# A change to a kernel

A Trainium2 kernel in Tile for eight cores. Each change is traced through the code before it is run; then its result is given, and at the end why.

## The inputs

From the reference program:

~~~python
kernel_name = 'mk_seq_postln_d2_jaxref_r8_ff1b58'
~~~

The reference program's inputs, by name, type and shape, before any split over the cores:

~~~text
L0_attn_x: bfloat16 [2, 512, 512]
L0_attn_wq: bfloat16 [512, 4096]
L0_attn_wk: bfloat16 [512, 1024]
L0_attn_wv: bfloat16 [512, 1024]
L0_attn_wo: bfloat16 [4096, 512]
L0_ffn_w1: bfloat16 [1792, 512]
L0_ffn_mean_w1: bfloat16 [1792, 512]
L0_ffn_w2: bfloat16 [512, 1792]
L0_ffn_mean_w2: bfloat16 [512, 1792]
L0_ffn_w3: bfloat16 [1792, 512]
L0_ffn_mean_w3: bfloat16 [1792, 512]
L1_attn_Wq: bfloat16 [512, 512]
L1_attn_Wk: bfloat16 [128, 512]
L1_attn_Wv: bfloat16 [128, 512]
L1_attn_Wo: bfloat16 [512, 512]
L1_ffn_Wg: bfloat16 [1376, 512]
L1_ffn_Wu: bfloat16 [1376, 512]
L1_ffn_Wd: bfloat16 [512, 1376]
L1_ffn_ag: bfloat16 [1376]
L1_ffn_au: bfloat16 [1376]
L1_ffn_ad: bfloat16 [512]
~~~

## The kernel

This version passes the check below.

~~~python
import math
import ml_dtypes
import numpy as np
import concourse.bass as bass
from concourse import mybir
from concourse.kernels.custom_comms import mesh
BF = mybir.dt.bfloat16
F32 = mybir.dt.float32
I32 = mybir.dt.int32
U8 = mybir.dt.uint32
ALU = mybir.AluOpType
AF = mybir.ActivationFunctionType
AX = mybir.AxisListType
DEBUG = False
DUMPS = []
A8 = ("core_a", "core_b", "hbm")
GROUPS = [list(range(8))]
NPASS = 4
NEG = -1e30
LAG = 4
WARM0, WARM1 = 6, 16
FILL_AT = (4, 8, 11)
def input_shard_spec():
    return {
        "L0_attn_wq": (None, A8),
        "L0_attn_wk": (None, A8),
        "L0_attn_wv": (None, A8),
        "L0_ffn_w1": (A8, None),
        "L0_ffn_mean_w1": (A8, None),
        "L0_ffn_w2": (None, A8),
        "L0_ffn_mean_w2": (None, A8),
        "L0_ffn_w3": (A8, None),
        "L0_ffn_mean_w3": (A8, None),
        "L1_attn_Wq": (A8, None),
        "L1_attn_Wk": (A8, None),
        "L1_attn_Wv": (A8, None),
        "L1_attn_Wo": (A8, None),
        "L1_ffn_Wg": (A8, None),
        "L1_ffn_Wu": (A8, None),
        "L1_ffn_Wd": (None, A8),
        "L1_ffn_ag": (A8,),
        "L1_ffn_au": (A8,),
    }
def _normal_quantile(p):
    from statistics import NormalDist
    nd = NormalDist()
    return np.vectorize(nd.inv_cdf)(p)
def _tables():
    p = np.arange(128)[:, None]
    c = np.arange(128)[None, :]
    ident = (p == c).astype(np.float32)
    prev = np.where(c > p, 0.0, NEG)
    own = np.where(c <= p, 0.0, NEG)
    m256 = np.concatenate([prev, own], 1)
    mask = np.concatenate([m256, m256], 1)
    rot = np.zeros((128, 128), np.float32)
    for d in range(64):
        rot[d + 64, d] = -1.0
        rot[d, d + 64] = 1.0
    inv = 10000.0 ** (-np.arange(64) / 64.0)
    ang = np.arange(512)[None, :] * np.concatenate([inv, inv])[:, None]
    maskT = np.where(p > c, NEG, 0.0)
    triT = (p <= c).astype(np.float32)
    kadd = np.broadcast_to(64.0 * np.arange(1, 4)[None, :, None], (128, 3, 4)).reshape(128, 12)
    bt = np.concatenate([ident, mask, rot, np.cos(ang), np.sin(ang), maskT, triT, kadd, -ident], 1)
    bt = bt.astype(ml_dtypes.bfloat16)
    inv1 = 1.0 / 10000.0 ** (np.arange(0, 16, 2) / 16.0)
    pos = (np.arange(4)[None, :, None] * 128 + np.arange(128)[:, None, None])
    a1 = pos * inv1[None, None, :]
    cos1 = np.concatenate([np.cos(a1), np.cos(a1)], -1)
    sin1 = np.concatenate([-np.sin(a1), np.sin(a1)], -1)
    cos1 = np.concatenate([cos1, cos1], 1).reshape(128, 128)
    sin1 = np.concatenate([sin1, sin1], 1).reshape(128, 128)
    q = np.arange(128)[:, None] + 128 * np.arange(1, 4)[None, :]
    n = (q + 1).astype(np.float64)
    z = _normal_quantile(np.clip(1 - 123.5 / n, 0.01, 0.99))
    g = math.sqrt(2 * math.pi) * np.exp(z * z / 2) / n
    npre = np.broadcast_to(128.0 * np.arange(2, 5)[None, :], (128, 3))
    def ex(a):
        a = np.broadcast_to(a[:, None, :, None], (128, 2, 3, 4))
        return a.reshape(128, 24)
    ft = [cos1, sin1, ex(z), ex(g), ex(1.0 / npre), ex(np.sqrt(npre) * 1.1), ex(n), np.broadcast_to(np.arange(1, 25)[None, :], (128, 24))]
    return bt, np.concatenate(ft, 1).astype(np.float32)
def kernel(tc, ins, outs):
    nc = tc.nc
    V, S, P, T = nc.vector, nc.scalar, nc.gpsimd, nc.tensor
    bt_np, ft_np = _tables()
    bt_d = nc.inline_tensor(bt_np, name="tab_bf")
    ft_d = nc.inline_tensor(ft_np, name="tab_f32")
    def dump(name, ap, dt=F32):
        if not DEBUG:
            return
        d = nc.dram_tensor("dbg_" + name, list(ap.shape), ap.dtype)
        nc.sync.dma_start(out=d[:], in_=ap)
        DUMPS.append("dbg_" + name)
    def allgather(out_ap, in_ap):
        mesh.tile_mesh_allgather_device(tc, out_ap, in_ap, "R p f -> S p R f", replica_groups=GROUPS)
    def alltoall(out_ap, in_ap):
        mesh.tile_mesh_alltoall_device(tc, out_ap, in_ap, replica_groups=GROUPS)
    keep = tc.alloc_tile_pool(name="keep", bufs=1)
    bt = keep.tile([128, bt_np.shape[1]], BF, name="bt")
    ft = keep.tile([128, ft_np.shape[1]], F32, name="ft")
    o = 0
    ident = bt[:, 0:128]
    mask0 = bt[:, 128:640]
    rotm = bt[:, 640:768]
    cos0 = bt[:, 768:1280]
    sin0 = bt[:, 1280:1792]
    maskT = bt[:, 1792:1920]
    triT = bt[:, 1920:2048]
    kadd_b = bt[:, 2048:2060]
    negI = bt[:, 2060:2188]
    cos1 = ft[:, 0:128].rearrange("p (r d) -> p r d", r=8)
    sin1 = ft[:, 128:256].rearrange("p (r d) -> p r d", r=8)
    f24 = [ft[:, 256 + 24 * i:256 + 24 * (i + 1)] for i in range(6)]
    z_t, g_t, invn_t, bnd_t, nrow_t, cnt_t = f24
    iota8 = cnt_t[:, 0:8]
    ones_f = keep.tile([128, 128], F32, name="ones_f")
    V.memset(ones_f[:], 1.0)
    cvec = keep.tile([128, 2], BF, name="cvec")
    V.memset(cvec[:, 0:1], 1.0)
    V.memset(cvec[:, 1:2], 0.5)
    mhalf = keep.tile([128, 1], F32, name="mhalf")
    V.memset(mhalf[:], -0.5)
    xres = keep.tile([128, 512], BF, name="xres")
    allB = keep.tile([128, 8, 4, 160], BF, name="allB")
    mineC = keep.tile([128, 2, 4, 172], BF, name="mineC")
    mineD = keep.tile([86, 2, 512], BF, name="mineD")
    lnp = tc.alloc_tile_pool(name="lnp", bufs=1)
    def layernorm(ysrc, res, nm, want_f32=True):
        s = lnp.tile([128, 512], F32, name=nm + "s", tag="lns")
        V.tensor_tensor(out=s[:], in0=ysrc, in1=res, op=ALU.add)
        st = lnp.tile([128, 6], F32, name=nm + "st", tag="lnst")
        V.bn_stats(out=st[:], in_=s[:])
        mv = lnp.tile([128, 2], F32, name=nm + "mv", tag="lnmv")
        V.bn_aggr(out=mv[:], in_=st[:])
        ve = lnp.tile([128, 1], F32, name=nm + "ve", tag="lnve")
        V.tensor_scalar(out=ve[:], in0=mv[:, 1:2], scalar1=1e-5, scalar2=None, op0=ALU.add)
        rs = lnp.tile([128, 1], F32, name=nm + "rs", tag="lnrs")
        P.tensor_tensor(out=rs[:], in0=ve[:], in1=mhalf[:], op=ALU.pow)
        xb = lnp.tile([128, 512], BF, name=nm + "xb", tag="xb", bufs=2)
        V.tensor_scalar(out=xb[:], in0=s[:], scalar1=mv[:, 0:1], scalar2=rs[:], op0=ALU.subtract, op1=ALU.mult)
        xf = None
        if want_f32:
            xf = lnp.tile([128, 512], F32, name=nm + "xf", tag="xf", bufs=2)
            V.tensor_scalar(out=xf[:], in0=s[:], scalar1=mv[:, 0:1], scalar2=rs[:], op0=ALU.subtract, op1=ALU.mult)
        return xb, xf
    L0 = tc.alloc_tile_pool(name="l0", bufs=1)
    allA = [L0.tile([128, 8, 4, 224], BF, name=f"allA{i}") for i in range(2)]
    allW2 = L0.tile([112, 8, 2, 512], BF, name="allW2")
    L0w = tc.alloc_tile_pool(name="l0w", bufs=2)
    psA = tc.alloc_tile_pool(name="psA", bufs=6, space=bass.MemoryType.PSUM)
    psT = tc.alloc_tile_pool(name="psT", bufs=2, space=bass.MemoryType.PSUM)
    def pa(nm):
        return psA.tile([128, 512], F32, name=nm, tag="A")
    def pt(nm):
        return psT.tile([128, 1024], BF, name=nm, tag="T")
    def transpose(out, in_):
        n = in_.shape[0]
        T.transpose(out, in_, ident[:n, :n])
    wsrc = L0w.tile([128, 512], BF, name="wsrc", tag="raw")
    V.memset(wsrc[:], 0.0)
    wps = pa("warm0")
    for i in range(WARM0):
        T.matmul(wps[:], lhsT=wsrc[:, 0:128], rhs=wsrc[:], start=True, stop=True)
    x_in = ins["L0_attn_x"]
    x_sb = L0.tile([128, 8, 512], BF, name="x_sb", tag="xo1")
    nc.sync.dma_start(out=bt[:, 0:128], in_=bt_d[:, 0:128])
    nc.sync.dma_start(out=x_sb[:, 0:4, :], in_=x_in[0].rearrange("(j p) h -> p j h", p=128))
    wk = L0.tile([128, 4, 128], BF, name="wk")
    nc.sync.dma_start(out=wk[:], in_=ins["L0_attn_wk"][:].rearrange("(a p) n -> p a n", p=128))
    wq = L0.tile([128, 4, 512], BF, name="wq")
    nc.sync.dma_start(out=wq[:], in_=ins["L0_attn_wq"][:].rearrange("(a p) n -> p a n", p=128))
    nc.sync.dma_start(out=bt[:, 128:], in_=bt_d[:, 128:])
    wv = L0.tile([128, 4, 128], BF, name="wv")
    nc.sync.dma_start(out=wv[:], in_=ins["L0_attn_wv"][:].rearrange("(a p) n -> p a n", p=128))
    nc.sync.dma_start(out=x_sb[:, 4:8, :], in_=x_in[1].rearrange("(j p) h -> p j h", p=128))
    wraw = []
    for nm in ("w1", "w3"):
        pair = []
        for pre in ("L0_ffn_", "L0_ffn_mean_"):
            t = L0.tile([112, 2, 512], BF, name=pre + nm)
            nc.sync.dma_start(out=t[:], in_=ins[pre + nm][:].rearrange("(c p) h -> p c h", p=112))
            pair.append(t[:].rearrange("p c h -> p (c h)"))
        wraw.append(pair)
    pair = []
    for pre in ("L0_ffn_", "L0_ffn_mean_"):
        t = L0.tile([128, 4, 224], BF, name=pre + "w2")
        nc.sync.dma_start(out=t[:], in_=ins[pre + "w2"][:].rearrange("(a p) i -> p a i", p=128))
        pair.append(t[:].rearrange("p a i -> p (a i)"))
    wraw.append(pair)
    w1qkv = L0.tile([96, 512], BF, name="w1qkv")
    nc.sync.dma_start(out=w1qkv[0:64, :], in_=ins["L1_attn_Wq"][:])
    nc.sync.dma_start(out=w1qkv[64:80, :], in_=ins["L1_attn_Wk"][:])
    nc.sync.dma_start(out=w1qkv[80:96, :], in_=ins["L1_attn_Wv"][:])
    w1o = L0.tile([64, 512], BF, name="w1o")
    nc.sync.dma_start(out=w1o[:], in_=ins["L1_attn_Wo"][:])
    pid = nc.sync.partition_id()
    nc.sync.dma_start(out=xres[:], in_=x_in[:].rearrange("b s h -> (b s) h")[bass.ds(pid * 128, 128), :])
    wo = L0.tile([128, 32, 512], BF, name="wo")
    for c in range(4):
        nc.sync.dma_start(out=wo[:, 8 * c:8 * c + 8, :],
                          in_=ins["L0_attn_wo"][1024 * c:1024 * c + 1024, :].rearrange("(a p) n -> p a n", p=128))
    gu = []
    for wn, an in (("L1_ffn_Wg", "L1_ffn_ag"), ("L1_ffn_Wu", "L1_ffn_au")):
        t = L0.tile([86, 2, 512], BF, name=wn)
        nc.sync.dma_start(out=t[:], in_=ins[wn][:].rearrange("(c p) h -> p c h", p=86))
        a = L0.tile([86, 2], BF, name=an)
        nc.sync.dma_start(out=a[:], in_=ins[an][:].rearrange("(c p) -> p c", p=86))
        gu.append((t, a))
    wd = L0.tile([128, 4, 172], BF, name="wd")
    nc.sync.dma_start(out=wd[:], in_=ins["L1_ffn_Wd"][:].rearrange("(a p) i -> p a i", p=128))
    ad = L0.tile([128, 4], BF, name="ad")
    nc.sync.dma_start(out=ad[:], in_=ins["L1_ffn_ad"][:].rearrange("(a p) -> p a", p=128))
    nc.sync.dma_start(out=ft[:], in_=ft_d[:])
    xT = L0.tile([128, 4, 1024], BF, name="xT")
    def x_transpose(b):
        for kp in range(2):
            t = pt(f"xtp{b}{kp}")
            for kk in range(2):
                for j in range(4):
                    transpose(t[:, kk * 512 + j * 128:kk * 512 + j * 128 + 128],
                              x_sb[:, 4 * b + j, (2 * kp + kk) * 128:(2 * kp + kk) * 128 + 128])
            dst = xT[:, 2 * kp:2 * kp + 2, 512 * b:512 * b + 512]
            src = t[:].rearrange("p (k t) -> p k t", k=2)
            if kp == 0:
                S.copy(out=dst, in_=src)
            else:
                V.tensor_copy(out=dst, in_=src)
    qT = [[L0.tile([128, 512], BF, name=f"qT{h}{b}") for b in range(2)] for h in range(4)]
    kT = [L0.tile([128, 512], BF, name=f"kT{b}") for b in range(2)]
    vS = [L0.tile([128, 4, 128], BF, name=f"vS{b}") for b in range(2)]
    def proj_rope(w_ap, b, dst, nm):
        acc = pa("qa" + nm)
        for kc in range(4):
            T.matmul(acc[:], lhsT=w_ap[:, kc, :], rhs=xT[:, kc, 512 * b:512 * b + 512], start=kc == 0, stop=kc == 3)
        raw = L0w.tile([128, 512], BF, name="raw" + nm, tag="raw")
        S.copy(out=raw[:], in_=acc[:])
        r = pa("qr" + nm)
        T.matmul(r[:], lhsT=rotm, rhs=raw[:], start=True, stop=True)
        t1 = L0w.tile([128, 512], BF, name="t1" + nm, tag="t1")
        P.tensor_tensor(out=t1[:], in0=raw[:], in1=cos0, op=ALU.mult)
        t2 = L0w.tile([128, 512], BF, name="t2" + nm, tag="t2")
        V.tensor_tensor(out=t2[:], in0=r[:], in1=sin0, op=ALU.mult)
        V.tensor_tensor(out=dst, in0=t1[:], in1=t2[:], op=ALU.add)
    def proj_k(b):
        proj_rope(wk[:], b, kT[b][:], f"k{b}")
    def proj_q(b, h):
        proj_rope(wq[:, :, 128 * h:128 * h + 128], b, qT[h][b][:], f"q{b}{h}")
    def proj_v(b):
        acc = pa(f"v{b}")
        for j in range(4):
            for kc in range(4):
                T.matmul(acc[:, 128 * j:128 * j + 128], lhsT=xT[:, kc, (4 * b + j) * 128:(4 * b + j) * 128 + 128],
                         rhs=wv[:, kc, :], start=kc == 0, stop=kc == 3)
        S.copy(out=vS[b][:], in_=acc[:].rearrange("p (j d) -> p j d", j=4))
    oT = [L0.tile([128, 8, 256], BF, name=f"oT{i}") for i in range(2)]
    sm = 128.0 ** -0.5
    def unit_a(u):
        hp, blk = u // 8, u % 8
        b, j = blk // 4, blk % 4
        w0 = 128 if j == 0 else 0
        W = 256 - w0
        k0 = max(j - 1, 0) * 128
        pP = L0w.tile([128, 2, 256], BF, name=f"pP{u}", tag="pP")
        st = L0w.tile([128, 8], F32, name=f"st{u}", tag="st")
        s = pa(f"s{u}")
        s2 = s[:].rearrange("p (h k) -> p h k", h=2)[:, :, w0:256]
        m2 = mask0.rearrange("p (h k) -> p h k", h=2)[:, :, w0:256]
        T.matmul(s2, lhsT=ident, rhs=m2, start=True, stop=False)
        for hh in range(2):
            T.matmul(s2[:, hh, :], lhsT=qT[2 * hp + hh][b][:, j * 128:j * 128 + 128],
                     rhs=kT[b][:, k0:k0 + W], start=False, stop=hh == 1)
        V.reduce_max(out=st[:, 0:2], in_=s2, axis=AX.X)
        V.tensor_scalar(out=st[:, 2:4], in0=st[:, 0:2], scalar1=-sm, scalar2=None, op0=ALU.mult)
        for hh in range(2):
            S.activation(out=pP[:, hh, 0:W], in_=s2[:, hh, :], func=AF.Exp, scale=sm,
                         bias=st[:, 2 + hh:3 + hh], accum_out=st[:, 4 + hh:5 + hh])
        return pP, st
    def unit_b(u, ctx):
        pP, st = ctx
        hp, blk = u // 8, u % 8
        b, j = blk // 4, blk % 4
        W = 128 if j == 0 else 256
        kb0 = max(j - 1, 0)
        V.reciprocal(out=st[:, 6:8], in_=st[:, 4:6])
        for hh in range(2):
            V.tensor_scalar(out=pP[:, hh, 0:W], in0=pP[:, hh, 0:W], scalar1=st[:, 6 + hh:7 + hh], scalar2=None, op0=ALU.mult)
        nkb = W // 128
        t = pt(f"pt{u}")
        for hh in range(2):
            for kb in range(nkb):
                i = kb * 2 + hh
                transpose(t[:, i * 128:i * 128 + 128], pP[:, hh, kb * 128:kb * 128 + 128])
        pTs = L0w.tile([128, 2, 256], BF, name=f"pTs{u}", tag="pTs")
        S.copy(out=pTs[:, 0:nkb, :], in_=t[:, 0:nkb * 256].rearrange("p (k t) -> p k t", k=nkb))
        oacc = pa(f"o{u}")
        for kb in range(nkb):
            T.matmul(oacc[:, 0:256], lhsT=vS[b][:, kb0 + kb, :], rhs=pTs[:, kb, :], start=kb == 0, stop=kb == nkb - 1)
        V.tensor_copy(out=oT[hp][:, blk, :], in_=oacc[:, 0:256])
    part = keep.tile([128, 4], F32, name="part")
    V.memset(part[:], 0.0)
    def prep_diff(i):
        w, m = wraw[i]
        P.tensor_tensor(out=w, in0=w, in1=m, op=ALU.subtract)
    def prep_abs(i):
        w, m = wraw[i]
        np_, nf = w.shape
        junk = L0w.tile([128, 1024], BF, name=f"junk{i}", tag="junk", bufs=1)
        S.activation(out=junk[:np_, :nf], in_=w, func=AF.Abs, accum_out=part[:np_, i:i + 1])
        S.activation(out=w, in_=w, func=AF.Sign)
    coef = keep.tile([128, 4], F32, name="coef")
    def prep_coef():
        parts = keep.tile([128, 8, 4], F32, name="parts")
        allgather(parts[:], part[:])
        psum_ = keep.tile([128, 4], F32, name="psum_")
        V.reduce_sum(out=psum_[:], in_=parts[:].rearrange("p r f -> p f r"), axis=AX.X)
        cp = pa("cps")
        T.matmul(cp[:, 0:4], lhsT=ones_f[:], rhs=psum_[:], start=True, stop=True)
        V.tensor_scalar(out=coef[:], in0=cp[:, 0:4], scalar1=1.0 / (1792 * 512), scalar2=None, op0=ALU.mult)
    mineA = [L0.tile([128, 4, 224], BF, name=f"mineA{i}") for i in range(2)]
    def prep_a(i):
        w, m = wraw[i]
        wb = w.rearrange("p (c h) -> p c h", c=2)
        V.scalar_tensor_tensor(out=w, in0=w, scalar=coef[:112, i:i + 1], in1=m, op0=ALU.mult, op1=ALU.add)
        t = pt(f"wbt{i}")
        tv = t[:, 0:896].rearrange("p (k c) -> p k c", k=4)
        for c in range(2):
            for kc in range(4):
                transpose(tv[:, kc, c * 112:c * 112 + 112], wb[:, c, kc * 128:kc * 128 + 128])
        S.copy(out=mineA[i][:], in_=tv)
        allgather(allA[i][:].rearrange("p r k c -> p r (k c)"), mineA[i][:].rearrange("p k c -> p (k c)"))
    mineW2 = L0.tile([112, 2, 512], BF, name="mineW2")
    def prep_w2():
        w, m = wraw[2]
        w2b = w.rearrange("p (a i) -> p a i", a=4)
        V.scalar_tensor_tensor(out=w, in0=w, scalar=coef[:, 2:3], in1=m, op0=ALU.mult, op1=ALU.add)
        t = pt("w2bt")
        tv = t[:112, :].rearrange("p (c h) -> p c h", c=2)
        for c in range(2):
            for a in range(4):
                transpose(tv[:, c, a * 128:a * 128 + 128], w2b[:, a, c * 112:c * 112 + 112])
        S.copy(out=mineW2[:], in_=tv)
        allgather(allW2[:].rearrange("p r c h -> p r (c h)"), mineW2[:].rearrange("p c h -> p (c h)"))
    mineB = L0.tile([128, 4, 160], BF, name="mineB")
    def prep_b():
        t = pt("wB")
        tv = t[:, 0:640].rearrange("p (k c) -> p k c", k=4)
        for kc in range(4):
            transpose(tv[:, kc, 0:96], w1qkv[:, kc * 128:kc * 128 + 128])
            transpose(tv[:, kc, 96:160], w1o[:, kc * 128:kc * 128 + 128])
        V.tensor_copy(out=mineB[:], in_=tv)
        allgather(allB[:].rearrange("p r k c -> p r (k c)"), mineB[:].rearrange("p k c -> p (k c)"))
    def prep_c(i):
        w, a = gu[i]
        af = L0.tile([86, 2], F32, name=f"af{i}")
        P.tensor_copy(out=af[:], in_=a[:])
        for c in range(2):
            P.tensor_scalar(out=w[:, c, :], in0=w[:, c, :], scalar1=af[:, c:c + 1], scalar2=None, op0=ALU.mult)
        t = pt(f"wC{i}")
        tv = t[:, 0:688].rearrange("p (k c) -> p k c", k=4)
        for c in range(2):
            for kc in range(4):
                transpose(tv[:, kc, c * 86:c * 86 + 86], w[:, c, kc * 128:kc * 128 + 128])
        S.copy(out=mineC[:, i], in_=tv)
    def prep_d():
        adf = L0.tile([128, 4], F32, name="adf")
        P.tensor_copy(out=adf[:], in_=ad[:])
        for a in range(4):
            P.tensor_scalar(out=wd[:, a, :], in0=wd[:, a, :], scalar1=adf[:, a:a + 1], scalar2=None, op0=ALU.mult)
        t = pt("wD")
        tv = t[:86, :].rearrange("p (c h) -> p c h", c=2)
        for c in range(2):
            for a in range(4):
                transpose(tv[:, c, a * 128:a * 128 + 128], wd[:, a, c * 86:c * 86 + 86])
        V.tensor_copy(out=mineD[:], in_=tv)
    x_transpose(0)
    proj_k(0)
    proj_q(0, 0)
    proj_q(0, 1)
    proj_v(0)
    fillers = {
        0: [lambda: x_transpose(1), lambda: prep_diff(0)],
        1: [lambda: proj_k(1), lambda: proj_q(1, 0), lambda: prep_diff(1), lambda: prep_diff(2)],
        2: [lambda: proj_q(1, 1), lambda: proj_v(1), lambda: prep_abs(0), lambda: prep_abs(1)],
        3: [lambda: prep_abs(2), prep_coef],
        4: [lambda: proj_q(0, 2), lambda: prep_a(0)],
        5: [lambda: proj_q(0, 3), lambda: prep_a(1)],
        6: [lambda: proj_q(1, 2), prep_w2],
        7: [lambda: proj_q(1, 3), prep_b],
    }
    oR = L0.tile([128, 2, 8, 256], BF, name="oR", tag="xo1")
    ctxs = {}
    DEPTH = 2
    for u in range(DEPTH):
        ctxs[u] = unit_a(u)
    for u in range(16):
        for f in fillers.get(u, []):
            f()
        if u + DEPTH < 16:
            ctxs[u + DEPTH] = unit_a(u + DEPTH)
        unit_b(u, ctxs.pop(u))
        if u == 7:
            alltoall(oR[:, 0], oT[0][:])
    alltoall(oR[:, 1], oT[1][:])
    L0w.release()
    L0w = tc.alloc_tile_pool(name="l0f", bufs=1)
    y = pa("y0")
    for hp in range(2):
        for R in range(8):
            for hh in range(2):
                T.matmul(y[:], lhsT=oR[:, hp, R, 128 * hh:128 * hh + 128], rhs=wo[:, 4 * R + 2 * hp + hh, :],
                         start=hp == 0 and R == 0 and hh == 0, stop=hp == 1 and R == 7 and hh == 1)
    x1b, x1f = layernorm(y[:], xres[:], "x1")
    dump("x1", x1f[:])
    def rowT(xb, nm, pool):
        t = pt("xt" + nm)
        for kc in range(4):
            transpose(t[:, kc * 128:kc * 128 + 128], xb[:, kc * 128:kc * 128 + 128])
        xt = pool.tile([128, 4, 128], BF, name="xt" + nm, tag="xt")
        V.tensor_copy(out=xt[:], in_=t[:, 0:512].rearrange("p (k t) -> p k t", k=4))
        return xt
    def ffn(xt, GU, DN, pc, nm, pool):
        hT = pool.tile([128, 16, 128], BF, name="hT" + nm, tag="hT")
        for g4 in range(4):
            pg = []
            for i in range(2):
                acc = pa(f"f{nm}{g4}{i}")
                for c4 in range(4):
                    R, c = (g4 * 4 + c4) // 2, (g4 * 4 + c4) % 2
                    for kc in range(4):
                        T.matmul(acc[:pc, c4 * 128:c4 * 128 + 128], lhsT=GU(i)[:, R, kc, c * pc:c * pc + pc],
                                 rhs=xt[:, kc, :], start=kc == 0, stop=kc == 3)
                pg.append(acc)
            th = pool.tile([128, 512], BF, name=f"th{nm}{g4}", tag="th")
            S.activation(out=th[:pc, :], in_=pg[0][:pc, :], func=AF.Tanh, scale=0.5)
            a = pool.tile([128, 512], F32, name=f"a{nm}{g4}", tag="ffa")
            V.scalar_tensor_tensor(out=a[:pc, :], in0=th[:pc, :], scalar=1.0, in1=pg[0][:pc, :], op0=ALU.add, op1=ALU.mult)
            V.scalar_tensor_tensor(out=hT[:pc, 4 * g4:4 * g4 + 4, :].rearrange("p c t -> p (c t)"), in0=a[:pc, :],
                                   scalar=0.5, in1=pg[1][:pc, :], op0=ALU.mult, op1=ALU.mult)
        yy = pa("y" + nm)
        for ch in range(16):
            T.matmul(yy[:], lhsT=hT[:pc, ch, :], rhs=DN[:, ch // 2, ch % 2, :], start=ch == 0, stop=ch == 15)
        return yy
    xt1 = rowT(x1b, "1", L0w)
    y = ffn(xt1, lambda i: allA[i], allW2, 112, "f0", L0w)
    x2b, x2f = layernorm(y[:], x1f[:], "x2")
    dump("x2", x2f[:])
    prep_c(0)
    prep_c(1)
    prep_d()
    xt2 = rowT(x2b, "2", L0w)
    L1s = keep
    qkvs = L1s.tile([128, 8, 96], BF, name="qkvs")
    for half in range(2):
        acc = pa(f"qkv{half}")
        av = acc[:, 0:384].rearrange("p (r c) -> p r c", r=4)
        for kc in range(4):
            T.matmul(av, lhsT=xt2[:, kc, :], rhs=allB[:, 4 * half:4 * half + 4, kc, 0:96], start=kc == 0, stop=kc == 3)
        if half == 0:
            S.copy(out=qkvs[:, 0:4, :], in_=av)
        else:
            V.tensor_copy(out=qkvs[:, 4:8, :], in_=av)
    qkv = L1s.tile([128, 8, 96], BF, name="qkv")
    alltoall(qkv[:], qkvs[:])
    psT.release()
    psA.release()
    L0w.release()
    L0.release()
    L1 = tc.alloc_tile_pool(name="l1", bufs=1)
    L1w = tc.alloc_tile_pool(name="l1w", bufs=2)
    L1m = tc.alloc_tile_pool(name="l1m", bufs=14)
    psD = tc.alloc_tile_pool(name="psD", bufs=6, space=bass.MemoryType.PSUM)
    psC = tc.alloc_tile_pool(name="psC", bufs=2, space=bass.MemoryType.PSUM)
    def pD(nm):
        return psD.tile([128, 512], F32, name=nm, tag="D")
    def pC(nm):
        return psC.tile([128, 512], F32, name=nm, tag="C")
    allC = L1.tile([128, 8, 2, 4, 172], BF, name="allC")
    allD = L1.tile([86, 8, 2, 512], BF, name="allD")
    qaT = L1.tile([128, 8, 4, 32], BF, name="qaT")
    qaM = L1.tile([128, 8, 4, 32], BF, name="qaM")
    ka = L1.tile([128, 8, 4, 32], BF, name="ka")
    vA = L1.tile([128, 8, 17], BF, name="vA")
    P.memset(qaT[:], 0.0)
    P.memset(qaM[:], 0.0)
    P.memset(ka[:], 0.0)
    P.memset(ka[:, :, :, 16:18], -1.0)
    P.memset(vA[:], 1.0)
    zer = L1.tile([128, 272], BF, name="zer")
    P.memset(zer[:], 0.0)
    X = qkv[:, :, 0:80].rearrange("p r (h d) -> p r h d", h=5)
    cb = cos1.unsqueeze(2).to_broadcast([128, 8, 5, 16])
    sb_lo = sin1[:, :, 0:8].unsqueeze(2).to_broadcast([128, 8, 5, 8])
    sb_hi = sin1[:, :, 8:16].unsqueeze(2).to_broadcast([128, 8, 5, 8])
    r1 = L1.tile([128, 8, 5, 16], F32, name="r1")
    r2 = L1.tile([128, 8, 5, 16], F32, name="r2")
    V.tensor_tensor(out=r1[:], in0=X, in1=cb, op=ALU.mult)
    P.tensor_tensor(out=r2[:, :, :, 0:8], in0=X[:, :, :, 8:16], in1=sb_lo, op=ALU.mult)
    V.tensor_tensor(out=r2[:, :, :, 8:16], in0=X[:, :, :, 0:8], in1=sb_hi, op=ALU.mult)
    V.tensor_tensor(out=qaM[:, :, :, 0:16], in0=r1[:, :, 0:4, :], in1=r2[:, :, 0:4, :], op=ALU.add)
    V.tensor_tensor(out=ka[:, :, :, 0:16], in0=r1[:, :, 4:5, :].to_broadcast([128, 8, 4, 16]),
                    in1=r2[:, :, 4:5, :].to_broadcast([128, 8, 4, 16]), op=ALU.add)
    P.tensor_copy(out=qaT[:, :, :, 0:16], in_=qaM[:, :, :, 0:16])
    P.tensor_copy(out=vA[:, :, 0:16], in_=qkv[:, :, 80:96])
    vH = L1.tile([128, 8, 17], BF, name="vH")
    P.tensor_scalar(out=vH[:], in0=vA[:], scalar1=0.5, scalar2=None, op0=ALU.mult)
    def tr_blocks(src, blks, nm, dst, eng):
        t = psD.tile([128, 1024], BF, name=nm, tag="D")
        n = len(blks)
        for i, bl in enumerate(blks):
            T.transpose(t[:, i * 128:i * 128 + 128], src[:, bl].rearrange("p h d -> p (h d)"), ident)
        if eng is S:
            S.copy(out=dst, in_=t[:, 0:n * 128])
        else:
            V.tensor_copy(out=dst, in_=t[:, 0:n * 128])
    kT1 = L1.tile([128, 1024], BF, name="kT1")
    qT0 = L1.tile([128, 1024], BF, name="qT0")
    tr_blocks(ka, range(8), "tk", kT1[:], S)
    tr_blocks(qaM, range(8), "tq", qT0[:], V)
    gps = pC("gps")
    gv = gps[:, 0:102].rearrange("p (g d) -> p g d", g=6)
    for b in range(2):
        for j in range(1, 4):
            for kb in range(j + 1):
                T.matmul(gv[:, b * 3 + j - 1, :], lhsT=ka[:, 4 * b + kb].rearrange("p h d -> p (h d)"),
                         rhs=ka[:, 4 * b + kb, 0, 0:17], start=kb == 0, stop=kb == j)
    gs = L1.tile([128, 6, 17], BF, name="gs")
    V.tensor_copy(out=gs[:], in_=gv)
    us = L1.tile([128, 6, 4, 17], F32, name="us")
    for h in range(4):
        u = pD(f"u{h}")
        for bj in range(6):
            blk = (bj // 3) * 4 + bj % 3 + 1
            T.matmul(u[:, 17 * bj:17 * bj + 17], lhsT=qT0[32 * h:32 * h + 32, blk * 128:blk * 128 + 128],
                     rhs=gs[32 * h:32 * h + 32, bj, :], start=True, stop=True, tile_position=(32 * h, 0))
        uv = u[:, 0:102].rearrange("p (g d) -> p g d", g=6)
        if h % 2 == 0:
            V.tensor_copy(out=us[:, :, h, :], in_=uv)
        else:
            S.copy(out=us[:, :, h, :], in_=uv)
    warm = psC.tile([128, 512], F32, name="warm1", tag="C")
    for i in range(WARM1):
        T.matmul(warm[:], lhsT=ident, rhs=qT0[:, 0:512], start=True, stop=True)
    pr = L1.tile([128, 6, 4, 16], F32, name="pr")
    for b in range(2):
        V.tensor_tensor(out=pr[:, 3 * b:3 * b + 3], in0=us[:, 3 * b:3 * b + 3, :, 0:16],
                        in1=qaM[:, 4 * b + 1:4 * b + 4, :, 0:16], op=ALU.mult)
    st1 = L1.tile([128, 10, 24], F32, name="st1")
    m2, mean, var, tmp, sd, y0, gg, bd = [st1[:, i, :] for i in range(8)]
    V.reduce_sum(out=m2, in_=pr[:].rearrange("p g h d -> p (g h) d"), axis=AX.X)
    V.scalar_tensor_tensor(out=mean, in0=us[:, :, :, 16].rearrange("p g h -> p (g h)"), scalar=-1.0, in1=invn_t,
                           op0=ALU.mult, op1=ALU.mult)
    V.tensor_tensor(out=var, in0=m2, in1=invn_t, op=ALU.mult)
    V.tensor_tensor(out=tmp, in0=mean, in1=mean, op=ALU.mult)
    V.tensor_tensor(out=var, in0=var, in1=tmp, op=ALU.subtract)
    V.tensor_scalar(out=var, in0=var, scalar1=1e-20, scalar2=None, op0=ALU.max)
    yi = L1.tile([128, 24], I32, name="yi")
    V.tensor_scalar(out=yi[:], in0=var.bitcast(I32), scalar1=1, scalar2=None, op0=ALU.logical_shift_right)
    V.tensor_scalar(out=yi[:], in0=yi[:], scalar1=-1.0, scalar2=1597463007.0, op0=ALU.mult, op1=ALU.add)
    V.tensor_tensor(out=sd, in0=var, in1=yi[:].bitcast(F32), op=ALU.mult)
    W4 = [L1.tile([128, 4, 12], F32, name=f"W4{b}") for b in range(2)]
    V4 = [L1.tile([128, 4, 12], F32, name=f"V4{b}") for b in range(2)]
    G4 = [L1.tile([128, 4, 12], U8, name=f"G4{b}") for b in range(2)]
    N4 = [L1.tile([128, 4, 12], F32, name=f"N4{b}") for b in range(2)]
    V.tensor_tensor(out=tmp, in0=sd, in1=z_t, op=ALU.mult)
    qTt = [L1.tile([128, 384], BF, name=f"qTt{b}") for b in range(2)]
    def bc2(ap):
        return ap.unsqueeze(1).to_broadcast([128, 2, 12])
    def set_t(b, x_ap, y_ap):
        v4 = V4[b][:].rearrange("p (a s) c -> p a s c", s=2)
        hi = qaT[:, 4 * b + 1:4 * b + 4, :, 16]
        lo = qaT[:, 4 * b + 1:4 * b + 4, :, 17]
        x3 = x_ap.rearrange("p (j h) -> p j h", j=3)
        y3 = y_ap.rearrange("p (j h) -> p j h", j=3)
        V.tensor_tensor(out=hi, in0=x3, in1=y3, op=ALU.add)
        V.tensor_tensor(out=v4[:, :, 0, :], in0=bc2(x_ap), in1=bc2(y_ap), op=ALU.add)
        V.tensor_tensor(out=lo, in0=V4[b][:, 0, :].rearrange("p (j h) -> p j h", j=3), in1=hi, op=ALU.subtract)
    for b in range(2):
        c12 = slice(12 * b, 12 * b + 12)
        set_t(b, tmp[:, c12], mean[:, c12])
    V.tensor_tensor(out=gg, in0=sd, in1=g_t, op=ALU.mult)
    V.scalar_tensor_tensor(out=bd, in0=mean, scalar=-1.0, in1=mean, op0=ALU.mult, op1=ALU.max)
    V.tensor_tensor(out=bd, in0=bd, in1=sd, op=ALU.add)
    V.tensor_tensor(out=bd, in0=bd, in1=bnd_t, op=ALU.mult)
    for b in range(2):
        c12 = slice(12 * b, 12 * b + 12)
        P.tensor_copy(out=W4[b][:, 0, :], in_=bd[:, c12])
        P.tensor_copy(out=W4[b][:, 1, :], in_=nrow_t[:, c12])
        P.tensor_scalar(out=W4[b][:, 2, :], in0=bd[:, c12], scalar1=-1.0, scalar2=None, op0=ALU.mult)
        P.memset(W4[b][:, 3, :], 0.0)
    one_c, half_c = cvec[:, 0:1], cvec[:, 1:2]
    def kblk(b, h, kb):
        return kT1[32 * h:32 * h + 32, (4 * b + kb) * 128:(4 * b + kb) * 128 + 128]
    PARTS = (((0, 0, 1, 4), ), ((0, 1, 2, 4), (256, 2, 3, 4)), ((0, 1, 1, 2), (128, 2, 2, 3), (256, 3, 3, 4)))
    def tile_blocks(ti):
        return [(off + 128 * (j - j0), kb, j) for kb_, (off, kb, j0, j1) in enumerate(PARTS[ti]) for j in range(j0, j1)]
    def scores(D, ti, b, h, rows, r0, diag, late=False):
        for off, kb, j0, j1 in PARTS[ti]:
            if r0 == 0 and ti == 0:
                j0 = 0
            T.matmul(D[:, off:off + (j1 - j0) * 128], lhsT=kblk(b, h, kb),
                     rhs=rows[32 * h:32 * h + 32, (j0 - r0) * 128:(j1 - r0) * 128],
                     start=True, stop=not diag, tile_position=(32 * h, 0))
            if diag and not late:
                T.matmul(D[:, off:off + 128], lhsT=ident, rhs=maskT, start=False, stop=True)
    def threshold_rows(b, nm):
        tr_blocks(qaT, range(4 * b + 1, 4 * b + 4), nm, qTt[b][:], S)
    TILES = [(0, 0), (0, 1), (2, 2), (0, 3), (1, 0), (2, 1), (0, 2), (1, 3), (2, 0), (1, 1), (1, 2), (2, 3)]
    tri3 = triT.unsqueeze(1).to_broadcast([128, 3, 128])
    def on_act(ti, h):
        return ti < 2
    def update(b, ps, cnt):
        w4, v4, g4, n4 = W4[b], V4[b], G4[b], N4[b]
        c2 = bc2(cnt[:, 0:12])
        V.tensor_copy(out=v4[:].rearrange("p (a s) c -> p a s c", s=2)[:, :, 1, :], in_=c2)
        V.tensor_scalar(out=g4[:, 1:3, :], in0=c2, scalar1=128.5, scalar2=None, op0=ALU.is_ge)
        V.tensor_scalar(out=g4[:, 0:4:3, :], in0=c2, scalar1=128.5, scalar2=None, op0=ALU.is_lt)
        V.copy_predicated(out=w4[:], mask=g4[:], data=v4[:])
        if ps == NPASS - 1:
            put_t(b, w4[:, 0, :])
            return
        if ps == 0:
            d_ = n4[:, 0, :]
            V.scalar_tensor_tensor(out=d_, in0=v4[:, 1, :], scalar=-124.0, in1=gg[:, 12 * b:12 * b + 12],
                                   op0=ALU.add, op1=ALU.mult)
            P.tensor_copy(out=n4[:, 1, :], in_=v4[:, 0, :])
            set_t(b, n4[:, 1, :], d_)
        else:
            f_, rd = n4[:, 2, :], n4[:, 3, :]
            V.tensor_tensor(out=n4[:, 0:2, :], in0=w4[:, 0:2, :], in1=w4[:, 2:4, :], op=ALU.subtract)
            V.reciprocal(out=rd, in_=n4[:, 1, :])
            V.scalar_tensor_tensor(out=f_, in0=w4[:, 1, :], scalar=-123.5, in1=rd, op0=ALU.add, op1=ALU.mult)
            V.scalar_tensor_tensor(out=f_, in0=f_, scalar=0.98, in1=n4[:, 0, :], op0=ALU.min, op1=ALU.mult)
            set_t(b, f_, w4[:, 2, :])
    def put_t(b, t_ap):
        hi = qaT[:, 4 * b + 1:4 * b + 4, :, 16]
        lo = qaT[:, 4 * b + 1:4 * b + 4, :, 17]
        t3 = t_ap.rearrange("p (j h) -> p j h", j=3)
        V.tensor_copy(out=hi, in_=t3)
        V.tensor_tensor(out=lo, in0=t3, in1=hi, op=ALU.subtract)
    Y8 = [L1.tile([128, 12, 8], F32, name=f"Y8{b}") for b in range(2)]
    def below_a(b, j, h, direct):
        N = (j + 1) * 128
        A = pD(f"A{b}{j}{h}")
        T.matmul(A[:, 0:N], lhsT=qTt[b][32 * h:32 * h + 32, (j - 1) * 128:j * 128],
                 rhs=kT1[32 * h:32 * h + 32, 512 * b:512 * b + N], start=True, stop=not direct, tile_position=(32 * h, 0))
        return A
    def group_scores(b, j, heads, direct):
        N = (j + 1) * 128
        tiles = [below_a(b, j, h, direct) for h in heads]
        if direct:
            for A in tiles:
                T.matmul(A[:, N - 128:N], lhsT=ident, rhs=mask0[:, 128:256], start=False, stop=True)
        Rs = []
        for h, A in zip(heads, tiles):
            R = L1m.tile([128, 512], BF, name=f"R{b}{j}{h}", tag="R", bufs=4)
            S.activation(out=R[:, 0:N], in_=A[:, 0:N], func=AF.Relu, scale=1e8)
            Rs.append(R)
        return b, j, heads, direct, tiles, Rs
    def group_max(b, j, heads, direct, tiles, Rs):
        N = (j + 1) * 128
        if direct:
            for h, A, R in zip(heads, tiles, Rs):
                y = L1m.tile([128, 512], F32, name=f"y{b}{j}{h}", tag="y", bufs=2)
                V.scalar_tensor_tensor(out=y[:, 0:N], in0=R[:, 0:N], scalar=-1.0, in1=A[:, 0:N], op0=ALU.mult, op1=ALU.add)
                V.max(out=Y8[b][:, (j - 1) * 4 + h, :], in_=y[:, 0:N])
            return
        Bs = [below_a(b, j, h, True) for h in heads]
        for B in Bs:
            T.matmul(B[:, N - 128:N], lhsT=ident, rhs=mask0[:, 128:256], start=False, stop=False)
        for h, B, R in zip(heads, Bs, Rs):
            T.matmul(B[:, 0:N], lhsT=negI, rhs=R[:, 0:N], start=False, stop=True)
            V.max(out=Y8[b][:, (j - 1) * 4 + h, :], in_=B[:, 0:N])
    def select(b):
        w4 = W4[b]
        sel = L1.tile([128, 3, 96], F32, name=f"sel{b}")
        d, e, y = [sel[:, i, :].rearrange("p (c k) -> p c k", k=8) for i in range(3)]
        sm_ = L1.tile([128, 3, 12], F32, name=f"sm{b}")
        vd = L1.tile([128, 12], U8, name=f"vd{b}")
        rr, sum_, thr = [sm_[:, i, :] for i in range(3)]
        V.tensor_scalar(out=rr, in0=w4[:, 3, :], scalar1=-1.0, scalar2=128.0, op0=ALU.mult, op1=ALU.add)
        V.tensor_tensor(out=d, in0=iota8.unsqueeze(1).to_broadcast([128, 12, 8]),
                        in1=rr.unsqueeze(2).to_broadcast([128, 12, 8]), op=ALU.subtract)
        V.tensor_scalar(out=vd[:], in0=rr, scalar1=7.5, scalar2=None, op0=ALU.is_lt)
        V.scalar_tensor_tensor(out=e, in0=d, scalar=-1.0, in1=d, op0=ALU.add, op1=ALU.mult)
        V.tensor_scalar(out=e, in0=e, scalar1=0.0, scalar2=0.5, op0=ALU.is_equal, op1=ALU.mult)
        V.tensor_tensor(out=y, in0=e, in1=Y8[b][:], op=ALU.mult)
        V.reduce_sum(out=sum_, in_=y, axis=AX.X)
        V.tensor_tensor(out=thr, in0=sum_, in1=w4[:, 0, :], op=ALU.add)
        V.copy_predicated(out=w4[:, 2, :], mask=vd[:], data=thr)
        put_t(b, w4[:, 2, :])
    mx = L1.tile([128, 8, 4], F32, name="mx")
    qTm = [L1.tile([128, 512], BF, name=f"qTm{b}") for b in range(2)]
    def row_max(blk, h0):
        b, j = blk // 4, blk % 4
        N = (j + 1) * 128
        es = []
        for h in (h0, h0 + 1):
            e = pD(f"rs{blk}{h}")
            T.matmul(e[:, 0:N], lhsT=qT0[32 * h:32 * h + 32, blk * 128:blk * 128 + 128],
                     rhs=kT1[32 * h:32 * h + 32, 512 * b:512 * b + N], start=True, stop=False, tile_position=(32 * h, 0))
            es.append(e)
        for e in es:
            T.matmul(e[:, N - 128:N], lhsT=ident, rhs=mask0[:, 128:256], start=False, stop=True)
        for i, e in enumerate(es):
            V.reduce_max(out=mx[:, blk, h0 + i:h0 + i + 1], in_=e[:, 0:N], axis=AX.X)
    def max_rows(b):
        c4 = slice(4 * b, 4 * b + 4)
        P.tensor_copy(out=qaM[:, c4, :, 16], in_=mx[:, c4])
        P.tensor_tensor(out=qaM[:, c4, :, 17], in0=mx[:, c4], in1=qaM[:, c4, :, 16], op=ALU.subtract)
        tr_blocks(qaM, range(4 * b, 4 * b + 4), f"tm{b}", qTm[b][:], S)
    ee = {}
    def exps(b, h0, ti):
        n = 512 if ti == 0 else 384
        es = [pD(f"e{b}{h}{ti}") for h in (h0, h0 + 1)]
        for i, e in enumerate(es):
            if ti != 2:
                scores(e, ti, b, h0 + i, qTm[b], 0, ti == 0, late=True)
        if ti == 0:
            for e in es:
                T.matmul(e[:, 0:128], lhsT=ident, rhs=maskT, start=False, stop=True)
        if ti == 2:
            for i, e in enumerate(es):
                scores(e, ti, b, h0 + i, qTm[b], 0, True)
        for i, e in enumerate(es):
            t = L1.tile([128, n], BF, name=f"ee{b}{h0 + i}{ti}")
            S.activation(out=t[:], in_=e[:, 0:n], func=AF.Exp, scale=0.25)
            ee[b, h0 + i, ti] = t
    fills = []
    for b in range(2):
        fills += [lambda x=x, h=h: row_max(x, h) for x in range(4 * b, 4 * b + 4) for h in (0, 2)]
        fills += [lambda b=b: max_rows(b)]
        fills += [lambda b=b, h=h, k=k: exps(b, h, k) for k in range(3) for h in (0, 2)]
    fills = fills[::-1]
    cnts = {}
    pend = []
    def count_one():
        ps, b, n, mk = pend.pop(0)
        ti, h = TILES[n]
        if n == 0:
            cnts[b] = pC(f"cnt{ps}{b}")
            T.matmul(cnts[b][:, 0:12], lhsT=ident, rhs=kadd_b, start=True, stop=False)
        cnt = cnts[b]
        blocks = tile_blocks(ti)
        for i, (off, kb, j) in enumerate(blocks):
            col = (j - 1) * 4 + h
            T.matmul(cnt[:, col:col + 1], lhsT=mk[:, off:off + 128], rhs=half_c if on_act(ti, h) else one_c,
                     start=False, stop=n == 11 and i == len(blocks) - 1)
        if n == 11:
            update(b, ps, cnt)
    stream = tc.manual_schedule(engines={mybir.EngineType.PE})
    stream.__enter__()
    for ps in range(NPASS):
        for b in range(2):
            threshold_rows(b, f"tt{ps}{b}")
            for n, (ti, h) in enumerate(TILES):
                D = pD(f"D{ps}{b}{ti}{h}")
                scores(D, ti, b, h, qTt[b], 1, False)
                mk = L1m.tile([128, 384], BF, name=f"mk{ps}{b}{ti}{h}", tag="mk")
                if on_act(ti, h):
                    S.activation(out=mk[:], in_=D[:, 0:384], func=AF.Sign)
                else:
                    V.scalar_tensor_tensor(out=mk[:].rearrange("p (j q) -> p j q", j=3),
                                           in0=D[:, 0:384].rearrange("p (j q) -> p j q", j=3), scalar=0.0, in1=tri3,
                                           op0=ALU.is_ge, op1=ALU.mult)
                pend.append((ps, b, n, mk))
                if n % 2:
                    while len(pend) > LAG:
                        count_one()
                if n in FILL_AT and fills and (ps or b):
                    fills.pop()()
    while pend:
        count_one()
    for b in range(2):
        threshold_rows(b, f"th{b}")
        prev = None
        for j in (3, 2, 1):
            for heads, direct in (((0, 1), False), ((2, 3), True)):
                cur = group_scores(b, j, heads, direct)
                if prev:
                    group_max(*prev)
                prev = cur
                for _ in range(2):
                    if fills:
                        fills.pop()()
        group_max(*prev)
        select(b)
    while fills:
        fills.pop()()
    stream.__exit__(None, None, None)
    if DEBUG:
        dump("w40", W4[0][:])
        dump("w41", W4[1][:])
        dump("st1", st1[:, 0:4, :])
    allgather(allC[:].rearrange("p r i k c -> p r (i k c)"), mineC[:].rearrange("p i k c -> p (i k c)"))
    allgather(allD[:].rearrange("p r c h -> p r (c h)"), mineD[:].rearrange("p c h -> p (c h)"))
    osend = L1.tile([128, 8, 64], BF, name="osend")
    for b in range(2):
        threshold_rows(b, f"tf{b}")
        oacc = pC(f"oacc{b}")
        T.matmul(oacc[:, 0:272], lhsT=ident, rhs=zer[:], start=True, stop=False)
        ov = oacc[:, 0:272].rearrange("p (j h d) -> p j h d", j=4, h=4)
        def av(lhsT, j, h, kb, half, last=False):
            T.matmul(ov[:, j, h, :], lhsT=lhsT, rhs=vH[:, 4 * b + kb, :] if half else vA[:, 4 * b + kb, :],
                     start=False, stop=last)
        for h in range(4):
            av(ee[b, h, 0][:, 0:128], 0, h, 0, False)
            for ti in range(3):
                if on_act(ti, h):
                    o = 128 if ti == 0 else 0
                    for off, kb, j in tile_blocks(ti):
                        av(ee[b, h, ti][:, o + off:o + off + 128], j, h, kb, True)
        pend = []
        def flush(last):
            ti, h, p = pend.pop(0)
            blocks = tile_blocks(ti)
            for i, (off, kb, j) in enumerate(blocks):
                av(p[:, off:off + 128], j, h, kb, on_act(ti, h), last and i == len(blocks) - 1)
        for ti, h in TILES:
            D = pD(f"DF{b}{ti}{h}")
            scores(D, ti, b, h, qTt[b], 1, False)
            o = 128 if ti == 0 else 0
            E = ee[b, h, ti][:, o:o + 384]
            if on_act(ti, h):
                mk = L1m.tile([128, 384], BF, name=f"fm{b}{ti}{h}", tag="mk")
                S.activation(out=mk[:], in_=D[:, 0:384], func=AF.Sign)
                V.tensor_tensor(out=mk[:], in0=mk[:], in1=E, op=ALU.mult)
                p = mk
            else:
                V.scalar_tensor_tensor(out=E, in0=D[:, 0:384], scalar=0.0, in1=E, op0=ALU.is_ge, op1=ALU.mult)
                p = E
            pend.append((ti, h, p))
            if len(pend) > 4:
                flush(False)
        while pend:
            flush(len(pend) == 1)
        rl = L1w.tile([128, 4, 4], F32, name=f"rl1{b}", tag="rl1")
        V.reciprocal(out=rl[:], in_=ov[:, :, :, 16])
        V.tensor_tensor(out=osend[:, 4 * b:4 * b + 4, :].rearrange("p j (h d) -> p j h d", h=4), in0=ov[:, :, :, 0:16],
                        in1=rl[:].unsqueeze(3).to_broadcast([128, 4, 4, 16]), op=ALU.mult)
    orc = L1.tile([128, 8, 64], BF, name="orc")
    alltoall(orc[:], osend[:])
    psC.release()
    psD.release()
    psA = tc.alloc_tile_pool(name="psA2", bufs=5, space=bass.MemoryType.PSUM)
    psT = tc.alloc_tile_pool(name="psT2", bufs=3, space=bass.MemoryType.PSUM)
    ot = rowT(orc[:].rearrange("p r c -> p (r c)"), "o", L1w)
    y = pa("y1")
    for kc in range(4):
        T.matmul(y[:], lhsT=ot[:, kc, :], rhs=allB[:, :, kc, 96:160], start=kc == 0, stop=kc == 3)
    x3b, x3f = layernorm(y[:], x2f[:], "x3")
    dump("x3", x3f[:])
    xt3 = rowT(x3b, "3", L1w)
    y = ffn(xt3, lambda i: allC[:, :, i], allD, 86, "f1", L1w)
    x4b, _ = layernorm(y[:], x3f[:], "x4", want_f32=False)
    fin = L1.tile([128, 8, 512], BF, name="fin")
    allgather(fin[:], x4b[:])
    nc.sync.dma_start(out=outs[0][:].rearrange("b s h -> (b s) h").rearrange("(r p) f -> p r f", p=128), in_=fin[:])
    psT.release()
    psA.release()
    L1m.release()
    L1w.release()
    L1.release()
    lnp.release()
    keep.release()
~~~

## The check

Each version is built for the chip and then run in the instruction-level simulator with its race detector on. The run must end, and the outputs must be finite and agree with the reference within bounds. A version can fail by a data race, a semaphore race, a deadlock, NaN or inf, wrong values, a read of memory that it has not written, or a refusal by the build. The simulator fills memory that was never written with NaN and refuses most reads of bytes that still belong to an earlier tile. Tile gives a tile its slot at its first write; tiles of one tag take their slots in the order in which the code first writes them, while other ready work may be reordered; a deadlock over slots is found when the kernel is built. The race detector takes semaphore waits and drains, with what follows from them, as order. Queue order serves between TensorE's matmuls and transposes, except in the row-tile case below; on another engine it does not order a compute instruction's write after an earlier compute instruction's read, whatever the distance. It also counts as data races, when nothing orders them, two engines on one PSUM bank and 32-partition quadrant, reads included; two matmuls from different row tiles of one tiling mode into one bank and quadrant; and two Pool instructions in which different Q7 cores both read or both write the same 16 partitions, the cores being counted from each operand's start partition. A wait on an engine's compute instruction covers its earlier compute instructions. Most reads of SBUF or PSUM bytes last written under another tensor's name are refused, padding included.

## Change 1, to the kernel above

~~~diff
--- before.py
+++ after.py
@@ -127,6 +127,7 @@
     mineC = keep.tile([128, 2, 4, 172], BF, name="mineC")
     mineD = keep.tile([86, 2, 512], BF, name="mineD")
     lnp = tc.alloc_tile_pool(name="lnp", bufs=1)
+    late = []
     def layernorm(ysrc, res, nm, want_f32=True):
         s = lnp.tile([128, 512], F32, name=nm + "s", tag="lns")
         V.tensor_tensor(out=s[:], in0=ysrc, in1=res, op=ALU.add)
@@ -137,7 +138,8 @@
         ve = lnp.tile([128, 1], F32, name=nm + "ve", tag="lnve")
         V.tensor_scalar(out=ve[:], in0=mv[:, 1:2], scalar1=1e-5, scalar2=None, op0=ALU.add)
         rs = lnp.tile([128, 1], F32, name=nm + "rs", tag="lnrs")
-        P.tensor_tensor(out=rs[:], in0=ve[:], in1=mhalf[:], op=ALU.pow)
+        rs_ins = P.tensor_tensor(out=rs[:], in0=ve[:], in1=mhalf[:], op=ALU.pow)
+        late.append(rs_ins.ins)
         xb = lnp.tile([128, 512], BF, name=nm + "xb", tag="xb", bufs=2)
         V.tensor_scalar(out=xb[:], in0=s[:], scalar1=mv[:, 0:1], scalar2=rs[:], op0=ALU.subtract, op1=ALU.mult)
         xf = None
@@ -262,8 +264,8 @@
         w0 = 128 if j == 0 else 0
         W = 256 - w0
         k0 = max(j - 1, 0) * 128
-        pP = L0w.tile([128, 2, 256], BF, name=f"pP{u}", tag="pP")
-        st = L0w.tile([128, 8], F32, name=f"st{u}", tag="st")
+        pP = L0w.tile([128, 2, 256], BF, name=f"pP{u}", tag="pP", bufs=4)
+        st = L0w.tile([128, 8], F32, name=f"st{u}", tag="st", bufs=5)
         s = pa(f"s{u}")
         s2 = s[:].rearrange("p (h k) -> p h k", h=2)[:, :, w0:256]
         m2 = mask0.rearrange("p (h k) -> p h k", h=2)[:, :, w0:256]
@@ -292,8 +294,14 @@
             for kb in range(nkb):
                 i = kb * 2 + hh
                 transpose(t[:, i * 128:i * 128 + 128], pP[:, hh, kb * 128:kb * 128 + 128])
-        pTs = L0w.tile([128, 2, 256], BF, name=f"pTs{u}", tag="pTs")
+        pTs = L0w.tile([128, 2, 256], BF, name=f"pTs{u}", tag="pTs", bufs=3)
         S.copy(out=pTs[:, 0:nkb, :], in_=t[:, 0:nkb * 256].rearrange("p (k t) -> p k t", k=nkb))
+        return pTs
+    def unit_c(u, pTs):
+        hp, blk = u // 8, u % 8
+        b, j = blk // 4, blk % 4
+        nkb = 1 if j == 0 else 2
+        kb0 = max(j - 1, 0)
         oacc = pa(f"o{u}")
         for kb in range(nkb):
             T.matmul(oacc[:, 0:256], lhsT=vS[b][:, kb0 + kb, :], rhs=pTs[:, kb, :], start=kb == 0, stop=kb == nkb - 1)
@@ -302,7 +310,7 @@
     V.memset(part[:], 0.0)
     def prep_diff(i):
         w, m = wraw[i]
-        P.tensor_tensor(out=w, in0=w, in1=m, op=ALU.subtract)
+        V.tensor_tensor(out=w, in0=w, in1=m, op=ALU.subtract)
     def prep_abs(i):
         w, m = wraw[i]
         np_, nf = w.shape
@@ -391,26 +399,36 @@
     }
     oR = L0.tile([128, 2, 8, 256], BF, name="oR", tag="xo1")
     ctxs = {}
-    DEPTH = 2
+    pts = {}
+    DEPTH = 3
+    y = None
+    def out_proj(hp, R):
+        for hh in range(2):
+            T.matmul(y[:], lhsT=oR[:, hp, R, 128 * hh:128 * hh + 128], rhs=wo[:, 4 * R + 2 * hp + hh, :],
+                     start=hp == 0 and R == 0 and hh == 0, stop=hp == 1 and R == 7 and hh == 1)
     for u in range(DEPTH):
         ctxs[u] = unit_a(u)
-    for u in range(16):
+    for u in range(17):
         for f in fillers.get(u, []):
             f()
         if u + DEPTH < 16:
             ctxs[u + DEPTH] = unit_a(u + DEPTH)
-        unit_b(u, ctxs.pop(u))
-        if u == 7:
+        if u < 16:
+            pts[u] = unit_b(u, ctxs.pop(u))
+        if u:
+            unit_c(u - 1, pts.pop(u - 1))
+        if u == 8:
             alltoall(oR[:, 0], oT[0][:])
+        if u >= 13:
+            if y is None:
+                y = pa("y0")
+            out_proj(0, 2 * (u - 13))
+            out_proj(0, 2 * (u - 13) + 1)
     alltoall(oR[:, 1], oT[1][:])
     L0w.release()
     L0w = tc.alloc_tile_pool(name="l0f", bufs=1)
-    y = pa("y0")
-    for hp in range(2):
-        for R in range(8):
-            for hh in range(2):
-                T.matmul(y[:], lhsT=oR[:, hp, R, 128 * hh:128 * hh + 128], rhs=wo[:, 4 * R + 2 * hp + hh, :],
-                         start=hp == 0 and R == 0 and hh == 0, stop=hp == 1 and R == 7 and hh == 1)
+    for R in range(8):
+        out_proj(1, R)
     x1b, x1f = layernorm(y[:], xres[:], "x1")
     dump("x1", x1f[:])
     def rowT(xb, nm, pool):
@@ -446,9 +464,10 @@
     y = ffn(xt1, lambda i: allA[i], allW2, 112, "f0", L0w)
     x2b, x2f = layernorm(y[:], x1f[:], "x2")
     dump("x2", x2f[:])
-    prep_c(0)
-    prep_c(1)
-    prep_d()
+    with tc.issue_after(late[0]):
+        prep_c(0)
+        prep_c(1)
+        prep_d()
     xt2 = rowT(x2b, "2", L0w)
     L1s = keep
     qkvs = L1s.tile([128, 8, 96], BF, name="qkvs")
~~~

### Trace

1. The hunks, in order.
 - `late = []` is added beside `lnp`; `layernorm` appends `rs_ins.ins`, the Pool `pow`, to it.
 - `unit_a`: tag "pP" goes from 2 to 4 slots, tag "st" from 2 to 5.
 - `unit_b` loses its tail and returns `pTs` (3 slots). The new `unit_c` does the PV matmuls into `pa(f"o{u}")` and the copy to `oT`.
 - `prep_diff` moves from Pool to Vector.
 - The main loop: `DEPTH = 3`, 17 trips, `unit_c` one trip late, first alltoall at u=8, `y0` taken at u=13, half of the output projection moved into trips 13 to 16.
 - After the loop, only `out_proj(1, R)` remains.
 - `prep_c`, `prep_d` are wrapped in `tc.issue_after(late[0])`.

2. The `late` list. The first `layernorm` call is "x1", so `late[0]` is its `pow` on Pool. `scores` has a parameter also named `late`, which shadows the list only inside `scores`. The `issue_after` block comes after x2's layernorm, so every Pool instruction in it is traced later than `late[0]`. The new edges point backward in trace order and close no cycle. The lines of the return object that carry `.ins` are not printed.

3. Slots of "pP". At trip u, `unit_a(u+3)` is called before `unit_b(u)`, so pP of u, u+1, u+2 and u+3 are live: four. At u=1 pP4 takes the slot of pP0, whose last readers are the transposes of `unit_b(0)` at trip 0. At u=12 pP15 needs pP11, read at trip 11. Four slots hold. "st" with five is looser still.

4. Slots of "pTs". pTs(u) is written in trip u and read by `unit_c(u)` in trip u+1, so two are live. pTs3 reuses pTs0, whose reader is `unit_c(0)` in trip 1, before trip 3. This closes.

5. PSUM tag "A", six slots. Does `y0` stall the ring? `y0` is first written at u=13 by `out_proj(0, 0)`, which reads `oR[:, 0]`. That waits on the alltoall traced at u=8, which needs `oT[0]` blocks 0 to 7; the last, `unit_c(7)`, runs at u=8 just before it. No tile that comes after `y0` in the tag feeds that. o13, o14 and o15 rotate in the remaining five slots. No cycle.

6. Output projection indices. u=13 gives R 0,1; u=14 R 2,3; u=15 R 4,5; u=16 R 6,7. Then hp=1, R 0 to 7. `start` is true only at hp=0, R=0, hh=0 and `stop` only at hp=1, R=7, hh=1. The group has its own bank, so the `start` matmuls of the o tiles, which the Trainium skill says clear bits only in their own 2 KiB bank, do not disturb it. `out_proj` reads `y` through the closure; it is rebound to `ffn`'s result only later. The second alltoall follows `unit_c(15)` at u=16. This closes.

7. `prep_diff` on Vector: `w` and `m` are SBUF bf16, both at partition 0, [112,1024] or [128,896]. Two SBUF inputs start in one quadrant, so the operand is legal and the hang rule does not apply.

8. Space: pP grows by 2 KiB per partition, pTs by 1 KiB, st by little. wo 32 KiB, allA 28 KiB, allW2 16 KiB and the rest of L0 come to about 147000 bytes; with keep, lnp and L0w the total is about 197000 bytes, against about 208 KiB. It fits with over 5 KiB to spare.

9. `DEPTH` moves every `unit_a` one trip earlier. Are the projections it reads traced before it? The fillers are not in the diff, so they stay as printed.
 - `unit_a(0..2)`, before the loop: hp=0, b=0, reading qT[0][0], qT[1][0], kT[0]. `proj_k(0)`, `proj_q(0, 0)`, `proj_q(0, 1)` precede. Closed.
 - `unit_a(3)` at u=0: still b=0. Closed.
 - `unit_a(4)` at u=1: hp=0, blk=4, b=1, j=0. It reads `qT[2 * hp + hh][b]`, so qT[0][1] and qT[1][1], and kT[1]. Fillers for trips 0 and 1: `x_transpose(1)`, then `proj_k(1)` and `proj_q(1, 0)`. The latter writes `qT[0][1]`. `qT[1][1]` is written only by `proj_q(1, 1)`, which stands in `2: [lambda: proj_q(1, 1), lambda: proj_v(1), ...]`.

10. So at u=1, hh=1, the matmul `lhsT=qT[2 * hp + hh][b][:, j * 128:j * 128 + 128]` reads qT[1][1] columns 0 to 127 before any line has written that tile. With `DEPTH = 2`, `unit_a(4)` ran at u=2 after the fillers of trip 2. Could the scheduler put the write first? Dependencies follow the traced order: the read is traced first, so the later write in trip 2 becomes a write after a read, and is held behind it. No other line writes qT[1][1].

11. The remaining early calls. `unit_a(5)` at u=2 follows `proj_q(1, 1)`. `unit_a(8)` at u=5 needs qT[2][0] and qT[3][0]: fillers 4 and 5, closed. `unit_a(12)` at u=9 needs fillers 6 and 7, closed. vS[1] is first read by `unit_c(4)` at u=5, after `proj_v(1)`. Only unit 4 is broken.

12. Weighing. One read of a tile with no writer before it is certain on every schedule, and comes early. The simulator would meet never-written bytes there, as NaN or as a refused read; since the tile has no slot before its first write, the build might also stop on it. The class that names the cause is a read of memory never written. The forecast is a failure of that kind at unit 4.

Verdict before the run: it reads memory that it has not written, or goes out of bounds (chance of passing: 4 in 100).

### Result

The version read memory that it had not written, or went out of bounds.

~~~text
concourse.bass_interp.WorkerFailure: Worker process crashed during simulation: 1 (exit code 1), 2 (exit code 1), 3 (exit code 1), 4 (exit code 1), 5 (exit code 1), 6 (exit code 1), 7 (exit code 1), 8 (exit code 1)
Worker 1 raised RuntimeError: Attempt to read data for sbuf tensor qT11_191 (id: 42) accessed memory that's uninitialized
(The other workers' errors are in this exception's `raised`, and on stderr.)
~~~

## Trying a fix

Steps 9 and 10 found this fault: `qT11_191` in the message is `qT[1][1]`, read by `unit_a(4)` at u=1, while its only writer, `proj_q(1, 1)`, stands in the fillers of trip 2. `DEPTH = 3` set it off. The projection must move to trip 1.

~~~diff
--- before.py
+++ after.py
@@ -390,6 +390,6 @@
     fillers = {
         0: [lambda: x_transpose(1), lambda: prep_diff(0)],
-        1: [lambda: proj_k(1), lambda: proj_q(1, 0), lambda: prep_diff(1), lambda: prep_diff(2)],
-        2: [lambda: proj_q(1, 1), lambda: proj_v(1), lambda: prep_abs(0), lambda: prep_abs(1)],
+        1: [lambda: proj_k(1), lambda: proj_q(1, 0), lambda: proj_q(1, 1), lambda: prep_diff(1), lambda: prep_diff(2)],
+        2: [lambda: proj_v(1), lambda: prep_abs(0), lambda: prep_abs(1)],
         3: [lambda: prep_abs(2), prep_coef],
         4: [lambda: proj_q(0, 2), lambda: prep_a(0)],
~~~

With `proj_q(1, 1)` in trip 1, every line of `qT[1][1]` is written before `unit_a(4)`; `x_transpose(1)` in trip 0 supplies its input. The other early calls already follow their projections. No tile or byte is added, and the rotating "A", "raw", "t1" and "t2" tiles are used up inside the projection. What remains is a later fault hidden by the early crash, such as one around `y0` or `issue_after`; none is visible in the code. Chance of passing: 88 in 100.

The patched version passed the check.

The run confirms that the message is gone and the whole program passes; it was not run on a chip. The patch cures the fault and gives up no part of change 1: trip 1 only takes a projection from trip 2. The cause's "must move to trip 1" is too strict: trip 0, after `x_transpose(1)`, would also precede the read. No other printed call needs mending. No run tested the change's other hunks alone.

## Why change 1 failed

The rule that decides the case is the check's: a matmul's read of memory that no instruction has written is refused. The order comes from the code: dependencies follow the traced order, so a later write cannot be put before an earlier read. Before the change, `DEPTH = 2` protected the line, since unit 4 was scored after the fillers of trip 2. By the code, a chip would score that unit's second head from bytes that hold no query.

The trace in hindsight. Right outcome, right cause: steps 9 and 10 name it. Only step 9's "every `unit_a`" is too wide: units 0 and 1 stood before the loop with `DEPTH = 2` too, and units 2 to 15 are the ones that move. The result settles step 12's doubt: the build went through and the simulator refused the read.

Step 8 stands on recount: `wo` 32768, `allA` 28672, `allW2` 16384 and the other printed tiles of L0 sum to 147088 bytes per partition; with keep 25808, lnp 8232 and L0w 15520 the sum before padding is 196648, which leaves more than 5 KiB below about 208 KiB. The patched version builds with the same tiles, so space held.

Step 11, "Only unit 4 is broken", stands on recount, and the patched version passes with only that unit's missing projection moved.

To carry over. When a software pipeline is deepened so that a stage runs a trip earlier, check for each early call which trip's filler writes every operand it reads, above all at the first unit that switches to a new batch.
